# A change to a kernel

A Trainium2 kernel in raw Bass. Each change is traced through the code before it is run; then its result is given, and at the end why.

## The inputs

The reference program's inputs, by name, type and shape:

~~~text
x: float32 [16, 128, 256]
ctx_1024: float32 [16, 128, 256]
mask_BxSxS2_bf0: bool [16, 128, 128]
g_xattn: float32 [1]
g_ffn: float32 [1]
L0_xattn_Wq: float32 [256, 256]
L0_xattn_bq: float32 [256]
L0_xattn_Wk: float32 [256, 256]
L0_xattn_bk: float32 [256]
L0_xattn_Wv: float32 [256, 256]
L0_xattn_bv: float32 [256]
L0_xattn_Wo: float32 [256, 256]
L0_xattn_bo: float32 [256]
L0_ffn_Wqkv: float32 [6, 256, 3072]
L0_ffn_q_scale: float32 [6, 64]
L0_ffn_k_scale: float32 [6, 64]
L0_ffn_Wo: float32 [6, 1024, 256]
L0_ffn_ln_g: float32 [6, 256]
L0_ffn_ln_b: float32 [6, 256]
L0_ffn_W1: float32 [6, 256, 1364]
L0_ffn_b1: float32 [6, 1364]
L0_ffn_W2: float32 [6, 682, 256]
L0_ffn_b2: float32 [6, 256]
~~~

## The kernel

This version passes the check below. Parts that the changes do not touch are left out, as marked.

~~~python
from contextlib import ExitStack
import numpy as np
import concourse.bass as bass
from concourse import mybir
P = 128
ALU = mybir.AluOpType
ACT = mybir.ActivationFunctionType
F32 = mybir.dt.float32
F32R = mybir.dt.float32r
BF16 = mybir.dt.bfloat16
U8 = mybir.dt.uint8
AX_X = mybir.AxisListType.X
BATCH, SEQ, DIM = 16, 128, 256
KC = DIM // P
XH, XD = 16, 16
XPAD = 32
DEPTH, HEADS, DH = 6, 16, 64
WINDOW = 64
INNER = HEADS * DH
OC = INNER // P
FF = DIM * 4 * 2 // 3
FULL = FF // P
REST = FF - FULL * P
GATE0 = 64
HALF = DH // 2
CH = 512
HPC = CH // DH
GROUP = 4
TOK = 4 * SEQ
VA = DH + 1
XVA = XD + 1
NEG_MASK = -1e30
NEG_INF = -1e18
XW_LOADS = 16
XLINKS = 15
VECTORS = 9
PERIOD = ["S0", "O", "S1", "Q", "B0", "T0", "K", "V0", "W0", "T1", "B1", "C", "V1", "W1", "X"]
ACT_PERIOD = ["S0", "O", "Q", "S1", "B0", "T0", "K", "T1", "B1", "C"]
UNITS = 2 * BATCH
FFN_STEPS = [("U", 0), ("U", 1), ("D", 0), ("U", 2), ("M", 0), ("D", 1), ("U", 3), ("R", 0), ("D", 2),
             ("U", 4), ("N", 0), ("D", 3), ("U", 5), ("D", 4), ("D", 5), ("N", 1)]
def build(nc, x, ctx_1024, mask, g_xattn, g_ffn, Wq, bq, Wk, bk, Wv, bv, Wo, bo,
          Wqkv, q_scale, k_scale, Wout, ln_g, ln_b, W1, b1, W2, b2, rope, band, eye, out):
    with ExitStack() as stack:
        def sb(name, shape, dt=F32):
            return stack.enter_context(nc.sbuf_tensor(name, shape, dt))
        def sem(name):
            return stack.enter_context(nc.semaphore(name))
        bank = [stack.enter_context(nc.psum_tensor(f"bank{i}", [P, CH], F32)) for i in range(8)]
        X0 = sb("X0", [P, BATCH, SEQ])
        X1 = sb("X1", [P, BATCH, SEQ + 1])
# ... lines 52 to 60 left out
        ident = sb("ident", [P, P])
        ident_bf = sb("ident_bf", [P, P], BF16)
# ... lines 63 to 72 left out
        gates = sb("gates", [P, 4])
        half = sb("half", [P, 16])
        work = sb("work", [P, 12032])
        offset = [0]
        def part(n):
            a = offset[0]
            offset[0] += n
            assert offset[0] <= work.shape[1], offset[0]
            return work[:, a:a + n]
# ... lines 82 to 105 left out
        xwq = part(KC * XH * XPAD).rearrange("p (c h d) -> p c h d", c=KC, h=XH)
        xwk = part(KC * XH * XPAD).rearrange("p (c h d) -> p c h d", c=KC, h=XH)
        xwv = part(KC * DIM).rearrange("p (c n) -> p c n", c=KC)
        xwo = part(KC * DIM).rearrange("p (c n) -> p c n", c=KC)
        bqk = part(2 * 4).rearrange("p (a c) -> p a c", a=2)
        bvo = part(2 * DIM).rearrange("p (a n) -> p a n", a=2)
        xin = part(DIM)
        cin = part(DIM)
        mv = part(2)
        xnorm = part(DIM)
        xcent = part(DIM)
        tT = part(2 * KC * SEQ).rearrange("p (a c t) -> p a c t", a=2, c=KC)
        xqk = part(2 * 4 * SEQ).rearrange("p (a c t) -> p a c t", a=2, c=4)
        xv = part(XH * XVA).rearrange("p (h d) -> p h d", h=XH)
        xp = part(2 * CH).rearrange("p (b n) -> p b n", b=2)
        xpT = part(2 * CH).rearrange("p (b n) -> p b n", b=2)
        xo = part(DIM).rearrange("p (h d) -> p h d", h=XH)
        xoT = part(KC * SEQ).rearrange("p (c t) -> p c t", c=KC)
        x1 = part(DIM)
        xmax = part(16).rearrange("p (j i) -> p j i", j=4)
        xsum = part(16).rearrange("p (j i) -> p j i", j=4)
        xr = part(1)
        maskf = sb("maskf", [P, SEQ], BF16)
        mask8 = sb("mask8", [P, SEQ], U8)
        x1_dram = nc.dram_tensor("x_after_xattn", (BATCH, SEQ, DIM), F32, kind="Internal").ap()
        loaded = sem("constants_loaded")
        consts = sem("constants_ready")
        xw_loaded = sem("xattn_weights_loaded")
        x_in = sem("x_loaded")
        x1_out = sem("x1_stored")
        phase_done = sem("phase_done")
        consts_act, half_ok, v_ones = sem("constants_made"), sem("exponents_ready"), sem("ones_beside_values")
        chain, xvar_ready, xrstd, xn_made = sem("xattn_chain"), sem("xattn_variance"), sem("xattn_rstd"), sem("xattn_normalised")
        ctx_mm, xnT_mm, xT_copied = sem("ctx_transposed"), sem("xn_transposed"), sem("xattn_inputs_transposed")
        xk_mm, xv_mm, xq_mm, xqk_ready, xv_ready = (sem("xattn_k"), sem("xattn_v"), sem("xattn_q"), sem("xattn_qk_ready"),
                                                    sem("xattn_v_ready"))
        mask_made, xs_mm, xs_sub, xs_exp = sem("mask_made"), sem("xattn_scores"), sem("xattn_minus_max"), sem("xattn_probs")
        xt_mm, xpT_copied, xpv_mm, xo_norm = (sem("xattn_probs_transposed"), sem("xattn_probsT"), sem("xattn_pv"),
                                              sem("xattn_outs"))
        xoT_mm, xoT_copied, xwo_mm = sem("xattn_outs_transposed"), sem("xattn_outsT"), sem("xattn_wo")
        x1_made, x_mm, x_stored = sem("x1_made"), sem("x_transposed"), sem("x_stored")
# ... lines 147 to 169 left out
        fin_in, fin_mm, fin_ok, fin_out = sem("x1_loaded"), sem("x_back"), sem("out_ready"), sem("out_stored")
        def barrier(eng, phase):
            eng.drain().then_inc(phase_done, 1)
            eng.wait_ge(phase_done, phase * 4 + 4)
# ... lines 174 to 194 left out
        ATTN_N, FFN_N = KC * 3 + OC // 4, KC * 2 + 3
        PIECES = ATTN_N + FFN_N
# ... lines 197 to 228 left out
        def periods(engine, period):
# ... lines 230 to 243 left out
        def in_period(u, order=PERIOD):
            here = {"S": 0 <= u < UNITS, "T": 0 <= u < UNITS, "V": 0 <= u < UNITS, "Q": u + 2 < UNITS,
                    "K": u + 2 < UNITS, "B": 0 <= u + 1 < UNITS, "C": 0 <= u + 1 < UNITS, "O": u >= 1,
                    "W": u >= 4 and u % 4 == 0, "X": u % 2 == 1 and u + 3 < UNITS}
            return [(step[0], int(step[1:] or 0)) for step in order if here[step[0]]]
        block = stack.enter_context(nc.Block())
        @block.sync
        def _(sp):
# ... lines 252 to 265 left out
            for a, b in ((0, bv), (1, bo)):
                sp.dma_start(bvo[:, a, :], b.rearrange("(o n) -> o n", o=1).to_broadcast([P, DIM])).then_inc(xw_loaded, 16)
            with sp.Fori(0, BATCH) as b:
                sp.wait_ge(x1_made, b)
                sp.wait_ge(mask_made, b)
                sp.wait_ge(ctx_mm, b)
                sp.dma_start(xin, x[b]).then_inc(x_in, 16)
                sp.dma_start(cin, ctx_1024[b]).then_inc(x_in, 16)
                sp.dma_start(mask8[:, :], mask[b]).then_inc(x_in, 16)
                sp.wait_ge(x1_made, b + 1)
                sp.dma_start(x1_dram[b], x1).then_inc(x1_out, 16)
            sp.wait_ge(x1_out, BATCH * 16)
# ... lines 278 to 297 left out
            with sp.Fori(0, BATCH) as b:
                sp.wait_ge(fin_ok, b)
                sp.dma_start(xin, x1_dram[b]).then_inc(fin_in, 16)
                sp.wait_ge(fin_ok, b + 1)
                sp.dma_start(out[b], x1).then_inc(fin_out, 16)
            sp.wait_ge(fin_out, BATCH * 16)
        @block.tensor
        def _(pe):
# ... lines 306 to 309 left out
            with pe.Fori(0, BATCH) as b:
                pe.wait_ge(x_in, b * 48 + 48)
                pe.wait_ge(xo_norm, b * 4)
                for c in range(KC):
                    ins = pe.transpose(bank[0][:, c * P:(c + 1) * P], cin[:, c * P:(c + 1) * P], ident[:, :])
                ins.then_inc(ctx_mm, 1)
                pe.wait_ge(xn_made, b * 2 + 1)
                pe.wait_ge(xoT_copied, b)
                for c in range(KC):
                    ins = pe.transpose(bank[1][:, c * P:(c + 1) * P], xnorm[:, c * P:(c + 1) * P], ident[:, :])
                ins.then_inc(xnT_mm, 1)
                pe.wait_ge(xT_copied, b * 2 + 1)
                pe.wait_ge(x1_made, b)
                for j in range(4):
                    for c in range(KC):
                        ins = pe.matmul(bank[2][:, j * P:(j + 1) * P], xwk[:, c, 4 * j:4 * j + 4, :],
                                        tT[:, 1, c, :], start=(c == 0), stop=(c == KC - 1))
                ins.then_inc(xk_mm, 1)
                pe.wait_ge(x_stored, b)
                for c in range(KC):
                    ins = pe.matmul(bank[3][:, 0:DIM], tT[:, 1, c, :], xwv[:, c, :], start=(c == 0), stop=(c == KC - 1))
                ins.then_inc(xv_mm, 1)
                pe.wait_ge(xT_copied, b * 2 + 2)
                for j in range(4):
                    for c in range(KC):
                        ins = pe.matmul(bank[4][:, j * P:(j + 1) * P], xwq[:, c, 4 * j:4 * j + 4, :],
                                        tT[:, 0, c, :], start=(c == 0), stop=(c == KC - 1))
                ins.then_inc(xq_mm, 1)
                def scores(j):
                    pe.wait_ge(xs_sub, b * 4 + max(0, j - 1))
                    pe.matmul(bank[5 + j % 2][:, :], ident_bf[:, :], maskf[:, None, :].to_broadcast([P, GROUP, SEQ]),
                              start=True, stop=True)
                    for i in range(GROUP):
                        r = slice(XPAD * j, XPAD * j + XD)
                        ins = pe.matmul(bank[5 + j % 2][:, i * P:(i + 1) * P], xqk[r, 0, i, :], xqk[r, 1, i, :],
                                        start=False, stop=True, skip_group_check=True)
                    ins.then_inc(xs_mm, 1)
                pe.wait_ge(mask_made, b + 1)
                pe.wait_ge(xqk_ready, b + 1)
                pe.wait_ge(xv_ready, b + 1)
                scores(0)
                for j in range(4):
                    if j < 3:
                        scores(j + 1)
                    pe.wait_ge(xs_exp, b * 4 + j + 1)
                    pe.wait_ge(xpT_copied, b * 4 + j)
                    for i in range(GROUP):
                        ins = pe.transpose(bank[7][:, i * P:(i + 1) * P], xp[:, j % 2, i * P:(i + 1) * P], ident[:, :])
                    ins.then_inc(xt_mm, 1)
                    pe.wait_ge(xpT_copied, b * 4 + j + 1)
                    pe.wait_ge(xo_norm, b * 4 + j)
                    for i in range(GROUP):
                        ins = pe.matmul(bank[0][:, i * XVA:(i + 1) * XVA], xpT[:, j % 2, i * P:(i + 1) * P],
                                        xv[:, 4 * i + j, :], start=True, stop=True)
                    ins.then_inc(xpv_mm, 1)
                pe.wait_ge(xo_norm, b * 4 + 4)
                for c in range(KC):
                    ins = pe.transpose(bank[1][:, c * P:(c + 1) * P], xo[:, 8 * c:8 * c + 8, :], ident[:, :])
                ins.then_inc(xoT_mm, 1)
                pe.wait_ge(xoT_copied, b + 1)
                for c in range(KC):
                    ins = pe.matmul(bank[2][:, 0:DIM], xoT[:, c, :], xwo[:, c, :], start=(c == 0), stop=(c == KC - 1))
                ins.then_inc(xwo_mm, 1)
                pe.wait_ge(xn_made, b * 2 + 2)
                for c in range(KC):
                    ins = pe.transpose(bank[3][:, c * P:(c + 1) * P], xnorm[:, c * P:(c + 1) * P], ident[:, :])
                ins.then_inc(x_mm, 1)
            barrier(pe, 0)
            def chunk(bank_out, par, col):
                for k in range(KC):
                    ins = three(pe, bank_out, lambda s: xs[:, par, s, k, :], lambda s: wqkv[:, s, k, col:col + CH],
# ... lines 381 to 520 left out
        def _(act):
# ... lines 522 to 525 left out
            act.wait_ge(xw_loaded, XW_LOADS * 16)
            act.wait_ge(consts, 1)
            with act.Fori(0, BATCH) as b:
                act.wait_ge(ctx_mm, b + 1)
                act.wait_ge(xq_mm, b)
                nc.scalar.copy(tT[:, 1, :, :], bank[0][:, 0:DIM]).then_inc(xT_copied, 1)
                act.wait_ge(xnT_mm, b + 1)
                nc.scalar.copy(tT[:, 0, :, :], bank[1][:, 0:DIM]).then_inc(xT_copied, 1)
                for a, s, done in ((1, 2, xk_mm), (0, 4, xq_mm)):
                    act.wait_ge(done, b + 1)
                    act.wait_ge(xs_mm, b * 4)
                    for i in range(4):
                        ins = nc.scalar.activation(xqk[:, a, i, :], bank[s][:, i * P:(i + 1) * P], ACT.Identity,
                                                   bias=bqk[:, a, i:i + 1])
                ins.then_inc(xqk_ready, 1)
                for j in range(4):
                    act.wait_ge(xs_sub, b * 4 + j + 1)
                    nc.scalar.activation(xp[:, j % 2, :], xp[:, j % 2, :], ACT.Exp, scale=XD ** -0.5).then_inc(xs_exp, 1)
                    act.wait_ge(xt_mm, b * 4 + j + 1)
                    act.wait_ge(xpv_mm, b * 4 + max(0, j - 1))
                    nc.scalar.copy(xpT[:, j % 2, :], bank[7][:, :]).then_inc(xpT_copied, 1)
                act.wait_ge(xoT_mm, b + 1)
                act.wait_ge(xwo_mm, b)
                nc.scalar.copy(xoT[:, :, :], bank[1][:, 0:DIM]).then_inc(xoT_copied, 1)
# ... lines 550 to 637 left out
        def _(dve):
# ... lines 639 to 644 left out
            nc.vector.memset(xv[:, :, XD:XVA], 1.0).then_inc(consts, 1)
            dve.wait_ge(consts_act, 1)
            dve.wait_ge(xw_loaded, XW_LOADS * 16)
            dve.wait_ge(consts, 1)
            with dve.Fori(0, BATCH) as b:
                count = [0]
                def link(ins):
                    count[0] += 1
                    ins.then_inc(chain, 1)
                    dve.wait_ge(chain, b * XLINKS + count[0])
                def layernorm(src, k):
                    link(nc.vector.tensor_reduce(mv[:, 0:1], src, AX_X, ALU.add))
                    link(nc.vector.tensor_scalar(mv[:, 0:1], mv[:, 0:1], 1.0 / DIM, None, ALU.mult))
                    link(nc.vector.tensor_scalar(xcent, src, mv[:, 0:1], None, ALU.subtract))
                    nc.vector.tensor_tensor_reduce(out=xnorm, in0=xcent, in1=xcent, scale=1.0 / DIM, scalar=1e-5,
                                                   op0=ALU.mult, op1=ALU.add, accum_out=mv[:, 1:2]).then_inc(xvar_ready, 1)
                    dve.wait_ge(xrstd, b * 2 + k + 1)
                    nc.vector.tensor_scalar(xnorm, xcent, xr[:, 0:1], None, ALU.mult).then_inc(xn_made, 1)
                dve.wait_ge(x_in, b * 48 + 48)
                dve.wait_ge(x_mm, b)
                layernorm(xin, 0)
                dve.wait_ge(xs_mm, b * 4)
                nc.vector.tensor_scalar(maskf[:, :], mask8[:, :], NEG_INF, None, ALU.mult).then_inc(mask_made, 1)
                dve.wait_ge(xv_mm, b + 1)
                dve.wait_ge(xpv_mm, b * 4)
                nc.vector.tensor_tensor(xv[:, :, 0:XD], bank[3][:, 0:DIM].rearrange("p (h d) -> p h d", h=XH),
                                        bvo[:, 0, :].rearrange("p (h d) -> p h d", h=XH), ALU.add).then_inc(xv_ready, 1)
                def subtract_max(j):
                    dve.wait_ge(xs_mm, b * 4 + j + 1)
                    s3 = bank[5 + j % 2][:, :].rearrange("p (h t) -> p h t", h=GROUP)
                    link(nc.vector.tensor_reduce(xmax[:, j], s3, AX_X, ALU.max))
                    dve.wait_ge(xt_mm, b * 4 + max(0, j - 1))
                    nc.vector.tensor_tensor(xp[:, j % 2, :].rearrange("p (h t) -> p h t", h=GROUP), s3,
                                            xmax[:, j, :, None].to_broadcast([P, GROUP, SEQ]), ALU.subtract).then_inc(xs_sub, 1)
                subtract_max(0)
                for j in range(4):
                    if j < 3:
                        subtract_max(j + 1)
                    dve.wait_ge(xpv_mm, b * 4 + j + 1)
                    o3 = bank[0][:, 0:GROUP * XVA].rearrange("p (h d) -> p h d", h=GROUP)
                    link(nc.vector.reciprocal(xsum[:, j], o3[:, :, XD]))
                    nc.vector.tensor_tensor(xo.rearrange("p (i j) d -> p i j d", j=4)[:, :, j, :], o3[:, :, 0:XD],
                                            xsum[:, j, :, None].to_broadcast([P, GROUP, XD]), ALU.mult).then_inc(xo_norm, 1)
                dve.wait_ge(xwo_mm, b + 1)
                dve.wait_ge(x1_out, b * 16)
                link(nc.vector.tensor_tensor(x1, bank[2][:, 0:DIM], bvo[:, 1, :], ALU.add))
                nc.vector.scalar_tensor_tensor(out=x1, in0=x1, scalar=gates[:, 2:3], in1=xin, op0=ALU.mult,
                                               op1=ALU.add).then_inc(x1_made, 1)
                dve.wait_ge(x1_made, b + 1)
                dve.wait_ge(xnT_mm, b + 1)
                layernorm(x1, 1)
                dve.wait_ge(x_mm, b + 1)
                nc.vector.tensor_copy(X0[:, bass.ds(b, 1), :], bank[3][:, 0:P])
                nc.vector.tensor_copy(X1[:, bass.ds(b, 1), 1:SEQ + 1], bank[3][:, P:2 * P]).then_inc(x_stored, 1)
                assert count[0] == XLINKS, count
# ... lines 700 to 840 left out
            with dve.Fori(0, BATCH) as b:
# ... lines 842 to 845 left out
                dve.wait_ge(fin_in, b * 16 + 16)
                dve.wait_ge(fin_out, b * 16)
                nc.vector.scalar_tensor_tensor(out=x1, in0=bank[0][:, 0:DIM], scalar=gates[:, 3:4], in1=xin, op0=ALU.mult,
                                               op1=ALU.add).then_inc(fin_ok, 1)
        @block.gpsimd
        def _(pool):
            nc.gpsimd.memset(half[:, :], -0.5).then_inc(half_ok, 1)
            pool.wait_ge(half_ok, 1)
            with pool.Fori(0, BATCH) as b:
                for k in range(2):
                    pool.wait_ge(xvar_ready, b * 2 + k + 1)
                    pool.wait_ge(xn_made, b * 2 + k)
                    nc.gpsimd.tensor_tensor(xr[:, 0:1], mv[:, 1:2], half[:, 0:1], ALU.pow).then_inc(xrstd, 1)
            barrier(pool, 0)
            def finish(n, g, first):
                pool.wait_ge(rotated, g * 2 + n + 1)
                if not first:
                    pool.wait_ge(b_mm, g * 2 - 1 + n)
                nc.gpsimd.tensor_tensor(qkr[:, n, :], m1[:, n, :], m2[:, n, :], ALU.add).then_inc(rope_sum, 1)
                pool.wait_ge(norms, g * 2 + n + 1)
                if not first:
                    pool.wait_ge(qk_ready, g * 2 - 1 + n)
                nc.gpsimd.tensor_tensor(rnorm[:, n, :], norm2[:, n, :], half[:, 0:HPC], ALU.pow).then_inc(rnorms, 1)
                pool.wait_ge(rnorms, g * 2 + n + 1)
                pool.wait_ge(rope_sum, g * 2 + n + 1)
                q3 = qkr[:, n, :].rearrange("p (h d) -> p h d", h=HPC)
                nc.gpsimd.tensor_tensor(q3, q3, rnorm[:, n, :, None].to_broadcast([P, HPC, DH]), ALU.mult).then_inc(qk_ready, 1)
            with pool.Fori(0, DEPTH) as layer:
                for n in range(2):
                    finish(n, layer * UNITS, True)
                with pool.Fori(1, UNITS) as u:
                    for n in range(2):
                        finish(n, layer * UNITS + u, False)
                barrier(pool, layer * 2 + 1)
                for t in range(4):
                    gt = layer * 4 + t
                    pool.wait_ge(var_ok, gt + 1)
                    pool.wait_ge(bc_mm, gt)
                    nc.gpsimd.tensor_tensor(rstd4, var4, half[:, 0:4], ALU.pow).then_inc(rstd_ok, 1)
                barrier(pool, layer * 2 + 2)
_INS = ['x', 'ctx_1024', 'mask_BxSxS2_bf0', 'g_xattn', 'g_ffn', 'L0_xattn_Wq', 'L0_xattn_bq', 'L0_xattn_Wk',
# ... lines 887 to 890 left out
    half = np.arange(0, DH, 2, dtype=f)
    freqs = np.arange(SEQ, dtype=f)[:, None] * (f(1.0) / f(10000.0) ** (half / f(DH)))[None, :]
    power = (np.arange(SEQ, dtype=f) - f(SEQ // 2)) / f(WINDOW // 2)
    scale = ((half + f(0.4 * DH)) / f(1.4 * DH))[None, :] ** power[:, None]
# ... lines 895 to 901 left out
def kernel(**inputs):
# ... lines 903 to 907 left out
    for name, a in given:
        a = np.ascontiguousarray(a)
        arrays[f"in_{name}_dram"] = a
        args.append(nc.dram_tensor(f"in_{name}_dram", a.shape, mybir.dt.from_np(a.dtype), kind="ExternalInput").ap())
    args.append(nc.dram_tensor("out_0_dram", (BATCH, SEQ, DIM), F32, kind="ExternalOutput").ap())
# ... lines 913 to 916 left out
~~~

## The check

Each version is built for the chip and then run in the instruction-level simulator with its race detector on. The run must end, and the outputs must be finite and agree with the reference within bounds. A version can fail by a data race, a semaphore race, a deadlock, NaN or inf, wrong values, a read of memory that it has not written, or a refusal by the build. The simulator fills memory that was never written with NaN and refuses most reads of bytes that still belong to an earlier tile. The race detector takes semaphore waits and drains, with what follows from them, as order. Queue order serves between TensorE's matmuls and transposes, except in the row-tile case below; on another engine it does not order a compute instruction's write after an earlier compute instruction's read, whatever the distance. It also counts as data races, when nothing orders them, two engines on one PSUM bank and 32-partition quadrant, reads included; two matmuls from different row tiles of one tiling mode into one bank and quadrant; and two Pool instructions in which different Q7 cores both read or both write the same 16 partitions, the cores being counted from each operand's start partition. A wait on an engine's compute instruction covers its earlier compute instructions. Most reads of SBUF or PSUM bytes last written under another tensor's name are refused, padding included.

## Change 1, to the kernel above

~~~diff
--- before.py
+++ after.py
@@ -32,10 +32,11 @@
 NEG_MASK = -1e30
 NEG_INF = -1e18
 XW_LOADS = 16
-XLINKS = 15
+XPERIOD = ["S0", "S1", "L0", "E0", "T0", "V0", "L1", "E1", "T1", "S2", "V1", "N0", "I0", "S3", "T2", "V2", "P0",
+           "K0", "N1", "T3", "Q0", "V3", "E2"]
 VECTORS = 9
-PERIOD = ["S0", "O", "S1", "Q", "B0", "T0", "K", "V0", "W0", "T1", "B1", "C", "V1", "W1", "X"]
-ACT_PERIOD = ["S0", "O", "Q", "S1", "B0", "T0", "K", "T1", "B1", "C"]
+PERIOD = ["S0", "O", "S1", "Q", "B0", "T0", "K", "B1", "V0", "W0", "T1", "C", "V1", "W1", "X"]
+ACT_PERIOD = ["O", "S0", "Q", "S1", "B0", "T0", "K", "T1", "B1", "C"]
 UNITS = 2 * BATCH
 FFN_STEPS = [("U", 0), ("U", 1), ("D", 0), ("U", 2), ("M", 0), ("D", 1), ("U", 3), ("R", 0), ("D", 2),
              ("U", 4), ("N", 0), ("D", 3), ("U", 5), ("D", 4), ("D", 5), ("N", 1)]
@@ -72,7 +73,7 @@
         b2_t = sb("b2_t", [P, KC])
         gates = sb("gates", [P, 4])
         half = sb("half", [P, 16])
-        work = sb("work", [P, 12032])
+        work = sb("work", [P, 15200])
         offset = [0]
         def part(n):
             a = offset[0]
@@ -109,41 +110,42 @@
         xwo = part(KC * DIM).rearrange("p (c n) -> p c n", c=KC)
         bqk = part(2 * 4).rearrange("p (a c) -> p a c", a=2)
         bvo = part(2 * DIM).rearrange("p (a n) -> p a n", a=2)
-        xin = part(DIM)
-        cin = part(DIM)
-        mv = part(2)
-        xnorm = part(DIM)
-        xcent = part(DIM)
+        def two(n):
+            return part(2 * n).rearrange("p (b n) -> p b n", b=2)
+        xin, cin, xres, x1 = two(DIM), two(DIM), two(DIM), two(DIM)
+        mean1, mean2 = part(2), part(2)
+        cent1, cent2 = part(DIM), part(DIM)
+        xnorm1, xnorm2 = part(DIM), part(DIM)
         tT = part(2 * KC * SEQ).rearrange("p (a c t) -> p a c t", a=2, c=KC)
         xqk = part(2 * 4 * SEQ).rearrange("p (a c t) -> p a c t", a=2, c=4)
-        xv = part(XH * XVA).rearrange("p (h d) -> p h d", h=XH)
-        xp = part(2 * CH).rearrange("p (b n) -> p b n", b=2)
-        xpT = part(2 * CH).rearrange("p (b n) -> p b n", b=2)
+        xv = part(2 * XH * XVA).rearrange("p (b h d) -> p b h d", b=2, h=XH)
+        xp, xpT = two(CH), two(CH)
         xo = part(DIM).rearrange("p (h d) -> p h d", h=XH)
         xoT = part(KC * SEQ).rearrange("p (c t) -> p c t", c=KC)
-        x1 = part(DIM)
-        xmax = part(16).rearrange("p (j i) -> p j i", j=4)
-        xsum = part(16).rearrange("p (j i) -> p j i", j=4)
-        xr = part(1)
-        maskf = sb("maskf", [P, SEQ], BF16)
-        mask8 = sb("mask8", [P, SEQ], U8)
+        xmax, xsum = [part(16).rearrange("p (j i) -> p j i", j=4) for _ in range(2)]
+        xr1, xr2 = part(1), part(1)
+        maskf = sb("maskf", [P, 2, SEQ], BF16)
+        mask8 = sb("mask8", [P, 2, SEQ], U8)
         x1_dram = nc.dram_tensor("x_after_xattn", (BATCH, SEQ, DIM), F32, kind="Internal").ap()
         loaded = sem("constants_loaded")
         consts = sem("constants_ready")
         xw_loaded = sem("xattn_weights_loaded")
-        x_in = sem("x_loaded")
-        x1_out = sem("x1_stored")
+        x_in = [sem("even_inputs_loaded"), sem("odd_inputs_loaded")]
+        x1_out = [sem("even_x1_stored"), sem("odd_x1_stored")]
         phase_done = sem("phase_done")
         consts_act, half_ok, v_ones = sem("constants_made"), sem("exponents_ready"), sem("ones_beside_values")
-        chain, xvar_ready, xrstd, xn_made = sem("xattn_chain"), sem("xattn_variance"), sem("xattn_rstd"), sem("xattn_normalised")
-        ctx_mm, xnT_mm, xT_copied = sem("ctx_transposed"), sem("xn_transposed"), sem("xattn_inputs_transposed")
-        xk_mm, xv_mm, xq_mm, xqk_ready, xv_ready = (sem("xattn_k"), sem("xattn_v"), sem("xattn_q"), sem("xattn_qk_ready"),
-                                                    sem("xattn_v_ready"))
+        link1, link2 = sem("x_norm_links"), sem("x1_norm_links")
+        var1, rstd1, norm1_ok = sem("x_variance"), sem("x_rstd"), sem("x_normalised")
+        var2, rstd2, norm2_ok = sem("x1_variance"), sem("x1_rstd"), sem("x1_normalised")
+        xmax_ok, xsum_ok, res_in = sem("xattn_max"), sem("xattn_sum_inverted"), [sem("even_residual_loaded"), sem("odd_residual_loaded")]
+        xnT_mm, xT_copied = sem("inputs_transposed"), sem("inputsT_copied")
+        xk_mm, xv_mm, xq_mm, xk_ready, xqk_ready, xv_ready = (sem("xattn_k"), sem("xattn_v"), sem("xattn_q"), sem("xattn_k_ready"),
+                                                              sem("xattn_q_ready"), sem("xattn_v_ready"))
         mask_made, xs_mm, xs_sub, xs_exp = sem("mask_made"), sem("xattn_scores"), sem("xattn_minus_max"), sem("xattn_probs")
         xt_mm, xpT_copied, xpv_mm, xo_norm = (sem("xattn_probs_transposed"), sem("xattn_probsT"), sem("xattn_pv"),
                                               sem("xattn_outs"))
         xoT_mm, xoT_copied, xwo_mm = sem("xattn_outs_transposed"), sem("xattn_outsT"), sem("xattn_wo")
-        x1_made, x_mm, x_stored = sem("x1_made"), sem("x_transposed"), sem("x_stored")
+        x1_sum, x1_made, x_mm, x_stored = sem("xattn_biased"), sem("x1_made"), sem("x_transposed"), sem("x_stored")
         norm_sum, cleared, fin_copied = sem("norm_sums_ready"), sem("work_cleared"), sem("x_copied_back")
         raw_in = [sem("raw_weights_loaded0"), sem("raw_weights_loaded1")]
         raw_hi = sem("weights_high_part")
@@ -226,6 +228,18 @@
             pe.matmul(out_ap, lhs(0), rhs(0), start=first, stop=False)
             pe.matmul(out_ap, lhs(0), rhs(1), start=False, stop=False)
             return pe.matmul(out_ap, lhs(1), rhs(0), start=False, stop=last)
+        def xperiods(engine, period):
+            period(-1, -1, 1)
+            period(0, 0, 1)
+            with engine.Fori(0, BATCH // 2 - 1) as two_:
+                period(1, two_ * 2 + 1, two_ + 2)
+                period(2, two_ * 2 + 2, two_ + 2)
+            period(BATCH - 1, BATCH - 1, BATCH // 2 + 1)
+            period(BATCH, BATCH, BATCH // 2 + 1)
+        def in_xperiod(p, kinds):
+            here = {**dict.fromkeys("STV", 0 <= p < BATCH), **dict.fromkeys("LIKQP", p + 1 < BATCH),
+                    **dict.fromkeys("EN", p >= 1)}
+            return [(step[0], int(step[1])) for step in XPERIOD if here[step[0]] and step[0] in kinds]
         def periods(engine, period):
             def run(layer):
                 g0 = layer * UNITS
@@ -265,16 +279,28 @@
                                  allow_slow_non_contiguous=True).then_inc(xw_loaded, 16)
             for a, b in ((0, bv), (1, bo)):
                 sp.dma_start(bvo[:, a, :], b.rearrange("(o n) -> o n", o=1).to_broadcast([P, DIM])).then_inc(xw_loaded, 16)
-            with sp.Fori(0, BATCH) as b:
-                sp.wait_ge(x1_made, b)
-                sp.wait_ge(mask_made, b)
-                sp.wait_ge(ctx_mm, b)
-                sp.dma_start(xin, x[b]).then_inc(x_in, 16)
-                sp.dma_start(cin, ctx_1024[b]).then_inc(x_in, 16)
-                sp.dma_start(mask8[:, :], mask[b]).then_inc(x_in, 16)
-                sp.wait_ge(x1_made, b + 1)
-                sp.dma_start(x1_dram[b], x1).then_inc(x1_out, 16)
-            sp.wait_ge(x1_out, BATCH * 16)
+            def load_inputs(b, par):
+                sp.dma_start(xin[:, par, :], x[b]).then_inc(x_in[par], 16)
+                sp.dma_start(cin[:, par, :], ctx_1024[b]).then_inc(x_in[par], 16)
+                sp.dma_start(mask8[:, par, :], mask[b]).then_inc(x_in[par], 16)
+            for b in range(2):
+                load_inputs(b, b)
+                sp.dma_start(xres[:, b, :], x[b]).then_inc(res_in[b], 16)
+            with sp.Fori(0, BATCH // 2 - 1) as two_:
+                for par in range(2):
+                    b = two_ * 2 + par
+                    sp.wait_ge(norm1_ok, b + 1)
+                    sp.wait_ge(xnT_mm, b + 1)
+                    sp.wait_ge(mask_made, b + 1)
+                    load_inputs(b + 2, par)
+                    sp.wait_ge(x1_made, b + 1)
+                    sp.dma_start(xres[:, par, :], x[b + 2]).then_inc(res_in[par], 16)
+                    sp.dma_start(x1_dram[b], x1[:, par, :]).then_inc(x1_out[par], 16)
+            for par in range(2):
+                sp.wait_ge(x1_made, BATCH - 1 + par)
+                sp.dma_start(x1_dram[BATCH - 2 + par], x1[:, par, :]).then_inc(x1_out[par], 16)
+            for par in range(2):
+                sp.wait_ge(x1_out[par], BATCH * 8)
             load_pieces(sp, list(attn_pieces(0)), 0)
             with sp.Fori(0, DEPTH) as layer:
                 after = sp.snap((layer + 1) % DEPTH)
@@ -297,9 +323,9 @@
             sp.wait_ge(phase_done, DEPTH * 8 + 4)
             with sp.Fori(0, BATCH) as b:
                 sp.wait_ge(fin_ok, b)
-                sp.dma_start(xin, x1_dram[b]).then_inc(fin_in, 16)
+                sp.dma_start(xin[:, 0, :], x1_dram[b]).then_inc(fin_in, 16)
                 sp.wait_ge(fin_ok, b + 1)
-                sp.dma_start(out[b], x1).then_inc(fin_out, 16)
+                sp.dma_start(out[b], x1[:, 0, :]).then_inc(fin_out, 16)
             sp.wait_ge(fin_out, BATCH * 16)
         @block.tensor
         def _(pe):
@@ -307,73 +333,84 @@
             pe.wait_ge(consts_act, 1)
             pe.wait_ge(xw_loaded, XW_LOADS * 16)
             pe.wait_ge(loaded, 80)
-            with pe.Fori(0, BATCH) as b:
-                pe.wait_ge(x_in, b * 48 + 48)
-                pe.wait_ge(xo_norm, b * 4)
-                for c in range(KC):
-                    ins = pe.transpose(bank[0][:, c * P:(c + 1) * P], cin[:, c * P:(c + 1) * P], ident[:, :])
-                ins.then_inc(ctx_mm, 1)
-                pe.wait_ge(xn_made, b * 2 + 1)
-                pe.wait_ge(xoT_copied, b)
-                for c in range(KC):
-                    ins = pe.transpose(bank[1][:, c * P:(c + 1) * P], xnorm[:, c * P:(c + 1) * P], ident[:, :])
-                ins.then_inc(xnT_mm, 1)
-                pe.wait_ge(xT_copied, b * 2 + 1)
-                pe.wait_ge(x1_made, b)
-                for j in range(4):
-                    for c in range(KC):
-                        ins = pe.matmul(bank[2][:, j * P:(j + 1) * P], xwk[:, c, 4 * j:4 * j + 4, :],
-                                        tT[:, 1, c, :], start=(c == 0), stop=(c == KC - 1))
-                ins.then_inc(xk_mm, 1)
-                pe.wait_ge(x_stored, b)
-                for c in range(KC):
-                    ins = pe.matmul(bank[3][:, 0:DIM], tT[:, 1, c, :], xwv[:, c, :], start=(c == 0), stop=(c == KC - 1))
-                ins.then_inc(xv_mm, 1)
-                pe.wait_ge(xT_copied, b * 2 + 2)
-                for j in range(4):
-                    for c in range(KC):
-                        ins = pe.matmul(bank[4][:, j * P:(j + 1) * P], xwq[:, c, 4 * j:4 * j + 4, :],
-                                        tT[:, 0, c, :], start=(c == 0), stop=(c == KC - 1))
-                ins.then_inc(xq_mm, 1)
-                def scores(j):
-                    pe.wait_ge(xs_sub, b * 4 + max(0, j - 1))
-                    pe.matmul(bank[5 + j % 2][:, :], ident_bf[:, :], maskf[:, None, :].to_broadcast([P, GROUP, SEQ]),
-                              start=True, stop=True)
-                    for i in range(GROUP):
-                        r = slice(XPAD * j, XPAD * j + XD)
-                        ins = pe.matmul(bank[5 + j % 2][:, i * P:(i + 1) * P], xqk[r, 0, i, :], xqk[r, 1, i, :],
-                                        start=False, stop=True, skip_group_check=True)
-                    ins.then_inc(xs_mm, 1)
-                pe.wait_ge(mask_made, b + 1)
-                pe.wait_ge(xqk_ready, b + 1)
-                pe.wait_ge(xv_ready, b + 1)
-                scores(0)
-                for j in range(4):
-                    if j < 3:
-                        scores(j + 1)
-                    pe.wait_ge(xs_exp, b * 4 + j + 1)
-                    pe.wait_ge(xpT_copied, b * 4 + j)
-                    for i in range(GROUP):
-                        ins = pe.transpose(bank[7][:, i * P:(i + 1) * P], xp[:, j % 2, i * P:(i + 1) * P], ident[:, :])
-                    ins.then_inc(xt_mm, 1)
-                    pe.wait_ge(xpT_copied, b * 4 + j + 1)
-                    pe.wait_ge(xo_norm, b * 4 + j)
-                    for i in range(GROUP):
-                        ins = pe.matmul(bank[0][:, i * XVA:(i + 1) * XVA], xpT[:, j % 2, i * P:(i + 1) * P],
-                                        xv[:, 4 * i + j, :], start=True, stop=True)
-                    ins.then_inc(xpv_mm, 1)
-                pe.wait_ge(xo_norm, b * 4 + 4)
-                for c in range(KC):
-                    ins = pe.transpose(bank[1][:, c * P:(c + 1) * P], xo[:, 8 * c:8 * c + 8, :], ident[:, :])
-                ins.then_inc(xoT_mm, 1)
-                pe.wait_ge(xoT_copied, b + 1)
-                for c in range(KC):
-                    ins = pe.matmul(bank[2][:, 0:DIM], xoT[:, c, :], xwo[:, c, :], start=(c == 0), stop=(c == KC - 1))
-                ins.then_inc(xwo_mm, 1)
-                pe.wait_ge(xn_made, b * 2 + 2)
-                for c in range(KC):
-                    ins = pe.transpose(bank[3][:, c * P:(c + 1) * P], xnorm[:, c * P:(c + 1) * P], ident[:, :])
-                ins.then_inc(x_mm, 1)
+            def xperiod(p, b, n):
+                par, nxt = p % 2, 1 - p % 2
+                for kind, j in in_xperiod(p, "STVIKQPE"):
+                    if kind == "S":
+                        if j == 0:
+                            pe.wait_ge(mask_made, b + 1)
+                            pe.wait_ge(xqk_ready, b + 1)
+                            pe.wait_ge(xk_ready, b + 1)
+                        pe.wait_ge(xs_sub, b * 4 + max(0, j - 1))
+                        pe.matmul(bank[2 + j % 2][:, :], ident_bf[:, :], maskf[:, par, None, :].to_broadcast([P, GROUP, SEQ]),
+                                  start=True, stop=True)
+                        for i in range(GROUP):
+                            r = slice(XPAD * j, XPAD * j + XD)
+                            ins = pe.matmul(bank[2 + j % 2][:, i * P:(i + 1) * P], xqk[r, 0, i, :], xqk[r, 1, i, :],
+                                            start=False, stop=True, skip_group_check=True)
+                        ins.then_inc(xs_mm, 1)
+                    elif kind == "T":
+                        pe.wait_ge(xs_exp, b * 4 + j + 1)
+                        pe.wait_ge(xpT_copied, b * 4 + j)
+                        for i in range(GROUP):
+                            ins = pe.transpose(bank[4][:, i * P:(i + 1) * P], xp[:, j % 2, i * P:(i + 1) * P], ident[:, :])
+                        ins.then_inc(xt_mm, 1)
+                    elif kind == "V":
+                        if j == 0:
+                            pe.wait_ge(xv_ready, b + 1)
+                        pe.wait_ge(xpT_copied, b * 4 + j + 1)
+                        pe.wait_ge(xo_norm, b * 4 + j)
+                        for i in range(GROUP):
+                            ins = pe.matmul(bank[5][:, i * XVA:(i + 1) * XVA], xpT[:, j % 2, i * P:(i + 1) * P],
+                                            xv[:, par, 4 * i + j, :], start=True, stop=True)
+                        ins.then_inc(xpv_mm, 1)
+                    elif kind == "I":
+                        pe.wait_ge(norm1_ok, b + 2)
+                        pe.wait_ge(x_in[nxt], n * 48)
+                        pe.wait_ge(xT_copied, b + 1)
+                        for a, src in ((0, cin[:, nxt, :]), (1, xnorm1)):
+                            for c in range(KC):
+                                k = 2 * a + c
+                                ins = pe.transpose(bank[0][:, k * P:(k + 1) * P], src[:, c * P:(c + 1) * P], ident[:, :])
+                        ins.then_inc(xnT_mm, 1)
+                    elif kind in "KQ":
+                        a, w, done = (0, xwk, xk_mm) if kind == "K" else (1, xwq, xq_mm)
+                        if kind == "K":
+                            pe.wait_ge(xT_copied, b + 2)
+                            pe.wait_ge(xqk_ready, b + 1)
+                        else:
+                            pe.wait_ge(xk_ready, b + 2)
+                        for h in range(4):
+                            for c in range(KC):
+                                ins = pe.matmul(bank[1][:, h * P:(h + 1) * P], w[:, c, 4 * h:4 * h + 4, :], tT[:, a, c, :],
+                                                start=(c == 0), stop=(c == KC - 1))
+                        ins.then_inc(done, 1)
+                    elif kind == "P":
+                        pe.wait_ge(xT_copied, b + 2)
+                        if p >= 1:
+                            pe.wait_ge(x1_made, b)
+                        for c in range(KC):
+                            ins = pe.matmul(bank[6][:, 0:DIM], tT[:, 0, c, :], xwv[:, c, :], start=(c == 0), stop=(c == KC - 1))
+                        ins.then_inc(xv_mm, 1)
+                    elif j == 0:
+                        pe.wait_ge(xo_norm, b * 4)
+                        if p >= 2:
+                            pe.wait_ge(x_stored, b - 1)
+                        for c in range(KC):
+                            ins = pe.transpose(bank[7][:, c * P:(c + 1) * P], xo[:, 8 * c:8 * c + 8, :], ident[:, :])
+                        ins.then_inc(xoT_mm, 1)
+                    elif j == 1:
+                        pe.wait_ge(xoT_copied, b)
+                        pe.wait_ge(xv_ready, b + 1 if p < BATCH else b)
+                        for c in range(KC):
+                            ins = pe.matmul(bank[6][:, 0:DIM], xoT[:, c, :], xwo[:, c, :], start=(c == 0), stop=(c == KC - 1))
+                        ins.then_inc(xwo_mm, 1)
+                    else:
+                        pe.wait_ge(norm2_ok, b)
+                        for c in range(KC):
+                            ins = pe.transpose(bank[7][:, c * P:(c + 1) * P], xnorm2[:, c * P:(c + 1) * P], ident[:, :])
+                        ins.then_inc(x_mm, 1)
+            xperiods(pe, xperiod)
             barrier(pe, 0)
             def chunk(bank_out, par, col):
                 for k in range(KC):
@@ -525,28 +562,33 @@
             nc.scalar.copy(band_bf[:, :], band_f[:, :]).then_inc(consts_act, 1)
             act.wait_ge(xw_loaded, XW_LOADS * 16)
             act.wait_ge(consts, 1)
-            with act.Fori(0, BATCH) as b:
-                act.wait_ge(ctx_mm, b + 1)
-                act.wait_ge(xq_mm, b)
-                nc.scalar.copy(tT[:, 1, :, :], bank[0][:, 0:DIM]).then_inc(xT_copied, 1)
-                act.wait_ge(xnT_mm, b + 1)
-                nc.scalar.copy(tT[:, 0, :, :], bank[1][:, 0:DIM]).then_inc(xT_copied, 1)
-                for a, s, done in ((1, 2, xk_mm), (0, 4, xq_mm)):
-                    act.wait_ge(done, b + 1)
-                    act.wait_ge(xs_mm, b * 4)
-                    for i in range(4):
-                        ins = nc.scalar.activation(xqk[:, a, i, :], bank[s][:, i * P:(i + 1) * P], ACT.Identity,
-                                                   bias=bqk[:, a, i:i + 1])
-                ins.then_inc(xqk_ready, 1)
-                for j in range(4):
-                    act.wait_ge(xs_sub, b * 4 + j + 1)
-                    nc.scalar.activation(xp[:, j % 2, :], xp[:, j % 2, :], ACT.Exp, scale=XD ** -0.5).then_inc(xs_exp, 1)
-                    act.wait_ge(xt_mm, b * 4 + j + 1)
-                    act.wait_ge(xpv_mm, b * 4 + max(0, j - 1))
-                    nc.scalar.copy(xpT[:, j % 2, :], bank[7][:, :]).then_inc(xpT_copied, 1)
-                act.wait_ge(xoT_mm, b + 1)
-                act.wait_ge(xwo_mm, b)
-                nc.scalar.copy(xoT[:, :, :], bank[1][:, 0:DIM]).then_inc(xoT_copied, 1)
+            def xperiod(p, b, n):
+                for kind, j in in_xperiod(p, "STIKQE"):
+                    if kind == "S":
+                        act.wait_ge(xs_sub, b * 4 + j + 1)
+                        nc.scalar.activation(xp[:, j % 2, :], xp[:, j % 2, :], ACT.Exp, scale=XD ** -0.5).then_inc(xs_exp, 1)
+                    elif kind == "T":
+                        act.wait_ge(xt_mm, b * 4 + j + 1)
+                        act.wait_ge(xpv_mm, b * 4 + max(0, j - 1))
+                        nc.scalar.copy(xpT[:, j % 2, :], bank[4][:, :]).then_inc(xpT_copied, 1)
+                    elif kind == "I":
+                        act.wait_ge(xnT_mm, b + 2)
+                        act.wait_ge(xq_mm, b + 1)
+                        nc.scalar.copy(tT[:, :, :, :], bank[0][:, :]).then_inc(xT_copied, 1)
+                    elif kind in "KQ":
+                        a, done, ready = (1, xk_mm, xk_ready) if kind == "K" else (0, xq_mm, xqk_ready)
+                        act.wait_ge(done, b + 2)
+                        if p >= 0:
+                            act.wait_ge(xs_mm, b * 4 + 4)
+                        for i in range(4):
+                            ins = nc.scalar.activation(xqk[:, a, i, :], bank[1][:, i * P:(i + 1) * P], ACT.Identity,
+                                                       bias=bqk[:, a, i:i + 1])
+                        ins.then_inc(ready, 1)
+                    elif j == 0:
+                        act.wait_ge(xoT_mm, b)
+                        act.wait_ge(xwo_mm, b - 1)
+                        nc.scalar.copy(xoT[:, :, :], bank[7][:, 0:DIM]).then_inc(xoT_copied, 1)
+            xperiods(act, xperiod)
             barrier(act, 0)
             def period(u, g, layer, pair):
                 for kind, e in in_period(u, ACT_PERIOD):
@@ -642,61 +684,77 @@
             nc.vector.memset(X1[:, :, 0:1], 0.0)
             nc.vector.memset(b1_t[:, :], 0.0)
             nc.vector.memset(w1[:, :, :, 2 * FULL, REST:GATE0].bitcast(F32), 0.0)
-            nc.vector.memset(xv[:, :, XD:XVA], 1.0).then_inc(consts, 1)
+            nc.vector.memset(xv[:, :, :, XD:XVA], 1.0).then_inc(consts, 1)
             dve.wait_ge(consts_act, 1)
             dve.wait_ge(xw_loaded, XW_LOADS * 16)
             dve.wait_ge(consts, 1)
-            with dve.Fori(0, BATCH) as b:
-                count = [0]
-                def link(ins):
-                    count[0] += 1
-                    ins.then_inc(chain, 1)
-                    dve.wait_ge(chain, b * XLINKS + count[0])
-                def layernorm(src, k):
-                    link(nc.vector.tensor_reduce(mv[:, 0:1], src, AX_X, ALU.add))
-                    link(nc.vector.tensor_scalar(mv[:, 0:1], mv[:, 0:1], 1.0 / DIM, None, ALU.mult))
-                    link(nc.vector.tensor_scalar(xcent, src, mv[:, 0:1], None, ALU.subtract))
-                    nc.vector.tensor_tensor_reduce(out=xnorm, in0=xcent, in1=xcent, scale=1.0 / DIM, scalar=1e-5,
-                                                   op0=ALU.mult, op1=ALU.add, accum_out=mv[:, 1:2]).then_inc(xvar_ready, 1)
-                    dve.wait_ge(xrstd, b * 2 + k + 1)
-                    nc.vector.tensor_scalar(xnorm, xcent, xr[:, 0:1], None, ALU.mult).then_inc(xn_made, 1)
-                dve.wait_ge(x_in, b * 48 + 48)
-                dve.wait_ge(x_mm, b)
-                layernorm(xin, 0)
-                dve.wait_ge(xs_mm, b * 4)
-                nc.vector.tensor_scalar(maskf[:, :], mask8[:, :], NEG_INF, None, ALU.mult).then_inc(mask_made, 1)
-                dve.wait_ge(xv_mm, b + 1)
-                dve.wait_ge(xpv_mm, b * 4)
-                nc.vector.tensor_tensor(xv[:, :, 0:XD], bank[3][:, 0:DIM].rearrange("p (h d) -> p h d", h=XH),
-                                        bvo[:, 0, :].rearrange("p (h d) -> p h d", h=XH), ALU.add).then_inc(xv_ready, 1)
-                def subtract_max(j):
-                    dve.wait_ge(xs_mm, b * 4 + j + 1)
-                    s3 = bank[5 + j % 2][:, :].rearrange("p (h t) -> p h t", h=GROUP)
-                    link(nc.vector.tensor_reduce(xmax[:, j], s3, AX_X, ALU.max))
-                    dve.wait_ge(xt_mm, b * 4 + max(0, j - 1))
-                    nc.vector.tensor_tensor(xp[:, j % 2, :].rearrange("p (h t) -> p h t", h=GROUP), s3,
-                                            xmax[:, j, :, None].to_broadcast([P, GROUP, SEQ]), ALU.subtract).then_inc(xs_sub, 1)
-                subtract_max(0)
-                for j in range(4):
-                    if j < 3:
-                        subtract_max(j + 1)
-                    dve.wait_ge(xpv_mm, b * 4 + j + 1)
-                    o3 = bank[0][:, 0:GROUP * XVA].rearrange("p (h d) -> p h d", h=GROUP)
-                    link(nc.vector.reciprocal(xsum[:, j], o3[:, :, XD]))
-                    nc.vector.tensor_tensor(xo.rearrange("p (i j) d -> p i j d", j=4)[:, :, j, :], o3[:, :, 0:XD],
-                                            xsum[:, j, :, None].to_broadcast([P, GROUP, XD]), ALU.mult).then_inc(xo_norm, 1)
-                dve.wait_ge(xwo_mm, b + 1)
-                dve.wait_ge(x1_out, b * 16)
-                link(nc.vector.tensor_tensor(x1, bank[2][:, 0:DIM], bvo[:, 1, :], ALU.add))
-                nc.vector.scalar_tensor_tensor(out=x1, in0=x1, scalar=gates[:, 2:3], in1=xin, op0=ALU.mult,
-                                               op1=ALU.add).then_inc(x1_made, 1)
-                dve.wait_ge(x1_made, b + 1)
-                dve.wait_ge(xnT_mm, b + 1)
-                layernorm(x1, 1)
-                dve.wait_ge(x_mm, b + 1)
-                nc.vector.tensor_copy(X0[:, bass.ds(b, 1), :], bank[3][:, 0:P])
-                nc.vector.tensor_copy(X1[:, bass.ds(b, 1), 1:SEQ + 1], bank[3][:, P:2 * P]).then_inc(x_stored, 1)
-                assert count[0] == XLINKS, count
+            def centre(src, mean, cent, scratch, link, base, ready):
+                nc.vector.tensor_reduce(mean[:, 0:1], src, AX_X, ALU.add).then_inc(link, 1)
+                dve.wait_ge(link, base + 1)
+                nc.vector.tensor_scalar(mean[:, 0:1], mean[:, 0:1], 1.0 / DIM, None, ALU.mult).then_inc(link, 1)
+                dve.wait_ge(link, base + 2)
+                nc.vector.tensor_scalar(cent, src, mean[:, 0:1], None, ALU.subtract).then_inc(link, 1)
+                dve.wait_ge(link, base + 3)
+                nc.vector.tensor_tensor_reduce(out=scratch, in0=cent, in1=cent, scale=1.0 / DIM, scalar=1e-5,
+                                               op0=ALU.mult, op1=ALU.add, accum_out=mean[:, 1:2]).then_inc(ready, 1)
+            def xperiod(p, b, n):
+                par, nxt = p % 2, 1 - p % 2
+                for kind, j in in_xperiod(p, "SVLPNE"):
+                    if kind == "S":
+                        dve.wait_ge(xs_mm, b * 4 + j + 1)
+                        s3 = bank[2 + j % 2][:, :].rearrange("p (h t) -> p h t", h=GROUP)
+                        nc.vector.tensor_reduce(xmax[:, j], s3, AX_X, ALU.max).then_inc(xmax_ok, 1)
+                        dve.wait_ge(xmax_ok, b * 4 + j + 1)
+                        dve.wait_ge(xt_mm, b * 4 + max(0, j - 1))
+                        nc.vector.tensor_tensor(xp[:, j % 2, :].rearrange("p (h t) -> p h t", h=GROUP), s3,
+                                                xmax[:, j, :, None].to_broadcast([P, GROUP, SEQ]), ALU.subtract).then_inc(xs_sub, 1)
+                    elif kind == "V":
+                        dve.wait_ge(xpv_mm, b * 4 + j + 1)
+                        if j == 0 and p >= 1:
+                            dve.wait_ge(xoT_mm, b)
+                        o3 = bank[5][:, 0:GROUP * XVA].rearrange("p (h d) -> p h d", h=GROUP)
+                        nc.vector.reciprocal(xsum[:, j], o3[:, :, XD]).then_inc(xsum_ok, 1)
+                        dve.wait_ge(xsum_ok, b * 4 + j + 1)
+                        nc.vector.tensor_tensor(xo.rearrange("p (i j) d -> p i j d", j=4)[:, :, j, :], o3[:, :, 0:XD],
+                                                xsum[:, j, :, None].to_broadcast([P, GROUP, XD]), ALU.mult).then_inc(xo_norm, 1)
+                    elif kind == "L" and j == 0:
+                        dve.wait_ge(x_in[nxt], n * 48)
+                        if p >= 0:
+                            dve.wait_ge(xnT_mm, b + 1)
+                        centre(xin[:, nxt, :], mean1, cent1, xnorm1, link1, b * 3 + 3, var1)
+                        if p >= 1:
+                            dve.wait_ge(xs_mm, b * 4)
+                        nc.vector.tensor_scalar(maskf[:, nxt, :], mask8[:, nxt, :], NEG_INF, None, ALU.mult).then_inc(mask_made, 1)
+                    elif kind == "L":
+                        dve.wait_ge(rstd1, b + 2)
+                        nc.vector.tensor_scalar(xnorm1, cent1, xr1, None, ALU.mult).then_inc(norm1_ok, 1)
+                    elif kind == "P":
+                        dve.wait_ge(xv_mm, b + 2)
+                        if p >= 1:
+                            dve.wait_ge(xpv_mm, b * 4)
+                        nc.vector.tensor_tensor(xv[:, nxt, :, 0:XD], bank[6][:, 0:DIM].rearrange("p (h d) -> p h d", h=XH),
+                                                bvo[:, 0, :].rearrange("p (h d) -> p h d", h=XH), ALU.add).then_inc(xv_ready, 1)
+                    elif kind == "N" and j == 0:
+                        dve.wait_ge(xwo_mm, b)
+                        dve.wait_ge(res_in[nxt], n * 16 - 16)
+                        dve.wait_ge(x1_out[nxt], n * 16 - 32)
+                        nc.vector.tensor_tensor(x1[:, nxt, :], bank[6][:, 0:DIM], bvo[:, 1, :], ALU.add).then_inc(x1_sum, 1)
+                        dve.wait_ge(x1_sum, b)
+                        nc.vector.scalar_tensor_tensor(out=x1[:, nxt, :], in0=x1[:, nxt, :], scalar=gates[:, 2:3],
+                                                       in1=xres[:, nxt, :], op0=ALU.mult, op1=ALU.add).then_inc(x1_made, 1)
+                        dve.wait_ge(x1_made, b)
+                        if p >= 2:
+                            dve.wait_ge(x_mm, b - 1)
+                        centre(x1[:, nxt, :], mean2, cent2, xnorm2, link2, b * 3 - 3, var2)
+                    elif kind == "N":
+                        dve.wait_ge(rstd2, b)
+                        nc.vector.tensor_scalar(xnorm2, cent2, xr2, None, ALU.mult).then_inc(norm2_ok, 1)
+                    elif j == 2:
+                        dve.wait_ge(x_mm, b)
+                        at = bass.ds(b - 1, 1)
+                        nc.vector.tensor_copy(X0[:, at, :], bank[7][:, 0:P])
+                        nc.vector.tensor_copy(X1[:, at, 1:SEQ + 1], bank[7][:, P:2 * P]).then_inc(x_stored, 1)
+            xperiods(dve, xperiod)
             barrier(dve, 0)
             nc.vector.memset(vals[:, :, DH:VA], 1.0).then_inc(v_ones, 1)
             def x_step(par, b, layer, reuse):
@@ -845,17 +903,23 @@
                 dve.wait_ge(fin_mm, b + 1)
                 dve.wait_ge(fin_in, b * 16 + 16)
                 dve.wait_ge(fin_out, b * 16)
-                nc.vector.scalar_tensor_tensor(out=x1, in0=bank[0][:, 0:DIM], scalar=gates[:, 3:4], in1=xin, op0=ALU.mult,
+                nc.vector.scalar_tensor_tensor(out=x1[:, 0, :], in0=bank[0][:, 0:DIM], scalar=gates[:, 3:4], in1=xin[:, 0, :], op0=ALU.mult,
                                                op1=ALU.add).then_inc(fin_ok, 1)
         @block.gpsimd
         def _(pool):
             nc.gpsimd.memset(half[:, :], -0.5).then_inc(half_ok, 1)
             pool.wait_ge(half_ok, 1)
-            with pool.Fori(0, BATCH) as b:
-                for k in range(2):
-                    pool.wait_ge(xvar_ready, b * 2 + k + 1)
-                    pool.wait_ge(xn_made, b * 2 + k)
-                    nc.gpsimd.tensor_tensor(xr[:, 0:1], mv[:, 1:2], half[:, 0:1], ALU.pow).then_inc(xrstd, 1)
+            def xperiod(p, b, n):
+                for kind, j in in_xperiod(p, "LN"):
+                    if j:
+                        continue
+                    if kind == "L":
+                        pool.wait_ge(var1, b + 2)
+                        nc.gpsimd.tensor_tensor(xr1, mean1[:, 1:2], half[:, 0:1], ALU.pow).then_inc(rstd1, 1)
+                    else:
+                        pool.wait_ge(var2, b)
+                        nc.gpsimd.tensor_tensor(xr2, mean2[:, 1:2], half[:, 0:1], ALU.pow).then_inc(rstd2, 1)
+            xperiods(pool, xperiod)
             barrier(pool, 0)
             def finish(n, g, first):
                 pool.wait_ge(rotated, g * 2 + n + 1)
~~~

### Trace

1. The diff, in order.
- Constants: `XLINKS` goes, `XPERIOD` comes. `PERIOD` moves "B1" ahead of "V0", and `ACT_PERIOD` moves "O" ahead of "S0".
- `work` grows from 12032 to 15200 columns.
- Buffers: `xin`, `cin`, `xres`, `x1`, `xv`, `maskf` and `mask8` become two-slot. Means, centres, norms and `xr` are split in two.
- Semaphores: `x_in`, `x1_out` and `res_in` are per parity. `link1/2`, `var1/2`, `rstd1/2`, `norm1_ok/norm2_ok`, `xmax_ok`, `xsum_ok`, `xk_ready` and `x1_sum` are new.
- `xperiods` and `in_xperiod` are added.
- SP: prologue loads, a loop of 7 pairs, and a tail; the final phase uses slot 0.
- PE, ACT, DVE and Pool: bodies become `xperiod`. Banks: 0 inputs, 1 K/Q, 2 and 3 scores, 4 probsT, 5 PV, 6 V projection and Wo, 7 outsT and the final transpose.

2. Space. From `xwq` through `bvo`, 3592 columns, unchanged. The old remainder is 5683: total 9275. The new one is 2048 + 4 + 512 + 512 + 512 + 1024 + 544 + 2048 + 512 + 32 + 2 = 7750: total 11342. Growth is 2067, and the limit grew by 3168, so `part` still fits. The total SBUF cannot be formed, since lines 52 to 72 are partly left out.

3. Trips. `xperiods` gives (p,b,n) = (-1,-1,1), (0,0,1), then (1,1,2), (2,2,2), (1,3,3), (2,4,3) … (1,13,8), (2,14,8), then (15,15,9), (16,16,9). Within the loop p is only 1 or 2 while b runs from 1 to 14. Python tests on p are therefore fixed at build: `p >= 2` is false for every odd b in the loop. This matters wherever such a test guards a wait.

4. Inputs. Does `x_in[nxt]` at `n * 48` match? At b=-1, slot 0 needs 48, batch 0. At b=1, n=2, slot 0 needs 96, which is batch 2, loaded by SP trip two_=0, par 0. At b=14, n=8, slot 1 needs 384, the eighth odd load, batch 15. Overwrite is held by `norm1_ok`, `xnT_mm` and `mask_made` at b+1. These cover the reads of `xin`, `cin` and `mask8`.

5. Residual and store. At b=1: `res_in[0]` ≥ 16, `x1_out[0]` ≥ 0. At b=3, n=3: 32 and 16, so batch 0 is stored before batch 2 overwrites slot 0. At b=16, n=9, slot 1: 128 and 112, both reachable. The `xres` reload waits `x1_made` at b+1, which follows the read.

6. Can the engines block each other? SP needs `x1_made` ≥ b before fetching batch b+2's inputs, and that is made in period b, while `L0` needing them is in period b+1. PE `I0` needs `norm1_ok` from DVE `L1`, which follows DVE `V0`; PE `V0` precedes `I0`. DVE `N0` needs `xwo_mm` from PE `E1`, queued right after PE `V0`. PE `P0` needs `x1_made` from `N0`, and `N0` precedes `S3` on DVE, whose scores PE issues earlier. PE `K0` follows `S3`, so ACT's `xs_mm` at `b*4+4` is met. No cycle appears.

7. Guards under `p >= 1`. These drop waits only at p=0 or -1. DVE `L0` waits `xs_mm` at `b*4` before rewriting `maskf[nxt]`, last used by batch b-1. `V0` waits `xoT_mm` at b before rewriting `xo`. At p=0 neither buffer has an earlier reader. These hold.

8. Guard `if p >= 2: dve.wait_ge(x_mm, b - 1)` in `N0`. At b=3 (p=1) it is absent. Can the scratch write to `xnorm2` overtake PE's transposes of it in period 2? DVE's own `E2` of period 2 executed `dve.wait_ge(x_mm, b)` with b=2, the same count. That line covers the omission.

9. Guard `if p >= 2: pe.wait_ge(x_stored, b - 1)` in PE `E0`. At b=1 it would be 0, but at b=3, 5 … 13 p is 1, so the needed wait is not emitted. Does any other wait replace it? `E0` writes `bank[7][:, c * P:(c + 1) * P]`, columns 0 to 255. In period 2, DVE `E2` waits `x_mm` ≥ 2 and then reads `bank[7][:, 0:P]` and `bank[7][:, P:2 * P]`, raising `x_stored` to 2 afterwards.

10. Every PE wait between its `E2` of period 2 and `E0` of period 3:
- `S0`: `mask_made` ≥ 4, from DVE `L0` of period 2; `xqk_ready` ≥ 4 and `xk_ready` ≥ 4, from ACT; `xs_sub` ≥ 12, from DVE `S3` of period 2.
- `S1`: `xs_sub` ≥ 12 again, since `max(0, j - 1)` is 0.
- `E0`: `xo_norm` ≥ 12, from DVE `V3` of period 2.

DVE's order ends `… "N1" … "V3", "E2"`, so all its increments listed precede `E2`. ACT's increments of `xqk_ready` rest on `xq_mm` and `xs_mm`, not on `x_stored`. `S2`, whose wait on `xs_sub` 13 would follow DVE's `E2`, comes after `E0` in `XPERIOD`.

11. So PE may write bank 7 for batch 2's `xo` while DVE still copies `X0` and `X1` of batch 1 from the same bank, all four quadrants. The Trainium skill states that a TensorE write and a VectorE read on one bank and quadrant at once are a hardware collision, and that engines are ordered only by semaphores. The ten score matmuls between make it likely to be late in time, but they are not an order the detector accepts.

12. Other places, briefly. Even periods keep the wait: b=4 asks for `x_stored` ≥ 3. ACT's read of bank 7 in `E0` precedes the final transpose, through `xoT_copied` at PE `E1`. Bank 6: PE `P0` waits `x1_made` at b and `E1` waits `xv_ready`. Bank 1: `K` waits `xqk_ready`, `Q` waits `xk_ready`. Bank 5 is held by `xo_norm`. Pool's `xr1` is rewritten only after `var1`, which covers DVE's earlier multiply. The reordered `PERIOD` steps have their bodies left out and cannot be judged here.

13. Weighing. Steps 9 to 11 give a pair of accesses unordered on every schedule, first at b=3. Nothing earlier in the first phase shows a fault, and no deadlock or refusal shows. The forecast is a data race on bank 7 between PE's `E0` transposes and DVE's `E2` copies, reported by the detector even if the values come out right.

Verdict before the run: it fails with a data race (chance of passing: 5 in 100).

### Result

The version failed with a data race.

~~~text
PsumBankConflict: PSUM bank conflict (core 0): PE WRITE(bank7) and the earlier DVE READ(bank7) both use PSUM bank 7, partitions 0-31, and nothing orders them: the earlier instruction is DVE instruction #106 and engine PE is only synchronized with DVE instructions through #104.
Prior Instruction I-3851 : DVE TensorCopy out=[dt.float32@X1_set:R[DVE_tmp_3858][[2064, 128], [1, 128]]] in=[dt.float32@bank7_set+128:[[512, 128], [1, 128]]]  update:S[x_stored]++1
Current Instruction I-512 :  PE Matmult wait:S[xattn_outs]>=R[PE_tmp_497] out=[dt.float32@bank7_set:[[512, 128], [1, 128]]] in=[dt.float32@ident_set:[[128, 128], [1, 128]], dt.float32@work_set+12844:[[15200, 128], [1, 128]]] start_tensor_calc=True stop_tensor_calc=True is_transpose=True tile_size=(128, 128) tile_position=(0, 0) 
~~~

## Trying a fix

Step 9 found this: PE I-512 is the `E0` transpose into bank 7, I-3851 the `E2` copy to `X1`. PE knows DVE only through #104, the copy is #106. The `p >= 2` guard must go; the same guard on `x_mm` is covered, as step 8 shows.

~~~diff
--- before.py
+++ after.py
@@ -395,6 +395,5 @@
                     elif j == 0:
                         pe.wait_ge(xo_norm, b * 4)
-                        if p >= 2:
-                            pe.wait_ge(x_stored, b - 1)
+                        pe.wait_ge(x_stored, b - 1)
                         for c in range(KC):
                             ins = pe.transpose(bank[7][:, c * P:(c + 1) * P], xo[:, 8 * c:8 * c + 8, :], ident[:, :])
~~~

Every `E0` now waits for the preceding batch's `X0` and `X1` copies. At b=1 the count is 0 and passes at once. At b=3 it is 2, raised by DVE's `E2` of period 2, whose own `x_mm` wait is met by PE's earlier `E2`, so no cycle arises. No buffer or increment is added. The remaining risk is a second fault hidden behind the first, mainly in the reordered `PERIOD` steps, whose bodies are left out. Chance of passing: 84 in 100.

The patched version passed the check.

The run confirms that the missing wait was the fault, and the check finds no second one behind it; the patched version was not run on a chip. The patch cures the fault. In the odd periods from b = 3 to b = 13 it now holds PE's `E0` transposes, and the work queued behind them on PE, until DVE's copies out of bank 7 are done; at b = 15, outside the loop, p is 15 and the wait was there already. The reordered `PERIOD` steps stay and pass. The printed code shows no other place that needs mending.

## Why change 1 failed

The rule is in the message, that two engines on one bank and the same partitions need an order, and the Trainium skill's PSUM page describes the same collision. Before the change, `pe.wait_ge(x_stored, b)` stood ahead of the next write to bank 3, from which `X0` and `X1` were then copied, on every trip.

A chip has the same missing order: an overlap raises a collision error and spoils data. Whether timing makes them overlap was not run.

The trace in hindsight. The forecast was right, by the right cause. Steps 9 and 10 decided it: the omitted `x_stored` wait, then the list of PE's other waits, whose DVE increments end at `V3`. The recounts hold: `xs_sub` and `xo_norm` at 12, `mask_made` at 4, ten score matmuls, 2067 columns of growth. Step 8 rightly cleared the other `p >= 2` guard: the patched version leaves it in place and passes. Step 12 left the reordered `PERIOD` steps open because their bodies are not printed; the patched version keeps that order and passes the check.

To carry over. When a loop body is traced with a stand-in constant for the period number, check each Python test that guards a wait against every runtime trip which that constant represents, and list the engine's remaining waits to see whether one covers the access that the guarded wait was there for, be it on a bank or on another buffer.
